# A change to a kernel

A Trainium2 kernel in raw Bass. Each change is traced through the code before it is run; then its result is given, and at the end why.

## The inputs

From the reference program:

~~~python
kernel_name = 'mk_vit_tower_d1_tok_img1024_r4_8557c3'
~~~

The reference program's inputs, by name, type and shape:

~~~text
x: float32 [64, 3, 64, 64]
L0_tok_W: float32 [256, 768]
L0_tok_b: float32 [256]
L0_tok_pos_emb: float32 [16, 256]
L0_attn_w_in: float32 [768, 256]
L0_attn_w_out: float32 [256, 256]
L0_attn_ln_gamma: float32 [256]
L0_attn_ln_beta: float32 [256]
L0_ffn_router_weight: float32 [8, 256]
L0_ffn_router_bias: float32 [8]
L0_ffn_gate_up_proj: float32 [8, 1024, 256]
L0_ffn_gate_up_proj_bias: float32 [8, 1024]
L0_ffn_down_proj: float32 [8, 256, 512]
L0_ffn_down_proj_bias: float32 [8, 256]
~~~

## The kernel

This version passes the check below. Parts that the changes do not touch are left out, as marked.

~~~python
from contextlib import ExitStack
import numpy as np
import concourse.bass as bass
from concourse import mybir
P = 128
ALU = mybir.AluOpType
ACT = mybir.ActivationFunctionType
AX = mybir.AxisListType.X
F32 = mybir.dt.float32
F32R = mybir.dt.float32r
BF16 = mybir.dt.bfloat16
IMAGES, CH, IMG, PS = 64, 3, 64, 16
GRID = IMG // PS
SEQ = GRID * GRID
TOK = IMAGES * SEQ
NT = TOK // P
HALF = TOK // 2
TPH = NT // 2
D = 256
DK = D // P
FEAT = CH * PS * PS
FK = FEAT // P
HEADS, DH = 16, 16
SCALE = 1.0 / 4.0
EXPERTS, INNER, TOPK = 8, 512, 4
IC = INNER // P
ALPHA, LIMIT = 1.702, 7.0
EPS = 1e-5
QKV = 5 * D
GU = DK * 2 * INNER
WCOLS = GU + IC * D
# ... lines 32 to 35 left out
C_ID, C_MASK, C_EVEN, C_ODD, C_COS, C_SIN, C_TRI = 0, 128, 160, 161, 162, 178, 194
C_COLS = C_TRI + EXPERTS * EXPERTS
def stages():
    def turn(t):
        return [("norm1", t), ("x1T", t)]
    def chunk(half, c, what):
        return [(kind, (half, c)) for kind in what]
# ... lines 43 to 101 stand in the diff
        def sem(name):
            return ctx.enter_context(nc.semaphore(name))
        banks = [ctx.enter_context(nc.psum_tensor(f"bank{i}", [P, 512], F32)) for i in range(RING)]
        scores = ctx.enter_context(nc.psum_tensor("scores", [P, 4, 512], F32))
        gate_ps, up_ps = [scores[:, 0, :], scores[:, 1, :]], [scores[:, 2, :], scores[:, 3, :]]
        y_ps = [banks[0], banks[1]]
        share_ps = [banks[2], banks[3]]
        const = sb("const", [P, C_COLS])
        ident = const[:, C_ID:C_ID + P]
        even, odd = const[:, C_EVEN:C_EVEN + 1], const[:, C_ODD:C_ODD + 1]
        sel = sb("sel", [P, EXPERTS, P], BF16)
        identb = sb("identb", [P, P], BF16)
        pos = sb("pos", [P, D])
        tokb = sb("tokb", [P, D])
# ... lines 116 to 121 left out
        bdown = sb("bdown", [EXPERTS, D])
# ... lines 123 to 125 left out
        bias = [sb(f"bias{i}", [P, 2 * IC]) for i in range(2)]
# ... lines 127 to 132 left out
        yacc = sb("yacc", [P, DK, TOK])
        wtok = yacc[:, :, 0:FK * D // DK].rearrange("p c (k n) -> p c k n", n=D)
        plain = [raw[1][:, 0:3 * DK * HALF], sb("plain_qk", [P, 3 * DK * HALF])[:]]
# ... lines 136 to 145 left out
        ah = halves[:, 0:2048].rearrange("p (b n) -> p b n", b=4)
        al = halves[:, 2048:4096].rearrange("p (b n) -> p b n", b=4)
# ... lines 148 to 150 left out
        e_sb = work[:, 0:2048].rearrange("p (b i y n) -> p b i y n", b=2, i=4, y=2)
# ... lines 152 to 156 left out
        den = sb("den", [P, 2, HEADS])
        rden = sb("rden", [P, 2, HEADS])
# ... lines 159 to 168 left out
        rank = sb("rank", [P, NT, EXPERTS])
        comb = sb("comb", [P, NT, EXPERTS])
        rest = sb("rest", [P, NT, EXPERTS])
        parts = sb("parts", [P, NT, 3, EXPERTS], BF16)
        cT = sb("cT", [P, TOK], BF16)
        flat_x1 = x1[0:EXPERTS].rearrange("p t n -> p (t n)")
        cTf = [flat_x1[:, 0:HALF], flat_x1[:, 3 * HALF:4 * HALF]]
        lgT = [flat_x1[:, HALF:2 * HALF], flat_x1[:, 2 * HALF:3 * HALF]]
        wtok_in, const_in, rows_in, wqkv_in, small_in = (sem(n) for n in ("wtok_in", "const_in", "rows_in",
                                                                         "wqkv_in", "small_in"))
        patch_in = [sem(f"patch_in{i}") for i in range(4)]
        raw_in = [sem(f"raw_in{i}") for i in range(2)]
        ready = sem("ring_ready")
        free = [sem(f"ring_free{i}") for i in range(RING)]
        chain, pchain, cz_ready = sem("dve_chain"), sem("pool_chain"), sem("cz_ready")
        wqh_ready, rwh_ready, rwl_ready = sem("wqh_ready"), sem("rwh_ready"), sem("rwl_ready")
        wql_ready = [sem(f"wql_ready{i}") for i in range(DK)]
        share_ready = sem("share_ready")
        identb_ready = sem("identb_ready")
        var_ready = [sem(f"var_ready{i}") for i in range(3)]
        rstd_ready = [sem(f"rstd_ready{i}") for i in range(3)]
# ... lines 190 to 196 stand in the diff
        s_done, m_done, a_done = sem("s_done"), sem("m_done"), sem("a_done")
# ... lines 198 to 210 stand in the diff
            sp.dma_start(wtok, A_wtok.rearrange("p (c k) n -> p c k n", c=DK)).then_inc(wtok_in, 16)
            sp.dma_start(patches[:, 0], A_x[0]).then_inc(patch_in[0], 16)
            sp.dma_start(patches[:, 1], A_x[1]).then_inc(patch_in[1], 16)
            sp.dma_start(pos[:], A_pos).then_inc(rows_in, 16)
            sp.dma_start(tokb[:], A_tokb.partition_broadcast(P)).then_inc(rows_in, 16)
            sp.dma_start(const[:], A_const).then_inc(const_in, 16)
# ... lines 217 to 219 left out
            for dst, src in ((rw, A_rw), (gamma, A_gamma.partition_broadcast(P)), (beta, A_beta.partition_broadcast(P)),
                             (rb, A_rb.partition_broadcast(P)), (wo, A_wo), (bdown, A_bdown), (sel, A_sel)):
                sp.dma_start(dst[:], src).then_inc(small_in, 16)
            for t in range(4, NT):
                arrived(sp, ("tok", t - 4))
# ... lines 225 to 229 left out
            sp.wait_ge(scored, TPH)
# ... lines 231 to 239 left out
            sp.wait_ge(out_done, 16 * NT)
# ... lines 241 to 243 left out
        def loop(eng, step, output):
# ... lines 245 to 251 left out
            for t in range(IC, NT):
# ... lines 253 to 257 left out
        def begins(it, p, slots):
            return isinstance(it, int) and it == 0 and p < slots
        def split_piece(it, p):
            k = p % (2 * IC) - 2
            if k < 0 or isinstance(it, int) and it == LAST and p >= 2 * IC:
                return None
            return it * 2 + p // (2 * IC) + 1, (p // (2 * IC) + 1) % 2, k
# ... lines 265 to 272 stand in the diff
                return nc.tensor.matmul(dst, wl, xhi, start=False, stop=last)
            def gate_up(it, p):
                s = p % 2
                e, half, m = (p // (2 * IC)) % 2, (p // IC) % 2, p % IC
                if p % (2 * IC) == 0:
# ... lines 278 to 280 left out
                for src, ps in ((0, gate_ps), (1, up_ps)):
                    if not begins(it, p, 2):
                        pe.wait_ge((gate_done, up_done)[src], it * PER + p - 1)
                    for c in range(DK):
                        col = c * 2 * INNER + src * INNER + m * P
                        last = split_product(ps[s], whi[e][:, col:col + P], wlo[e][:, col:col + P],
                                             xh[:, c, half * HALF:(half + 1) * HALF],
                                             xl[:, c, half * HALF:(half + 1) * HALF], c == 0, c == DK - 1)
                    last.then_inc(gu_ready, 1)
            def down(it, p):
                e, m, s = (p // (2 * IC)) % 2, p % IC, p % 4
                if p % (2 * IC) == 0:
                    n = (it * 2 + p // (2 * IC) + 1) * PIECES
# ... lines 294 to 308 stand in the diff
                if not begins(it, unit, 2):
                    pe.wait_ge(a_done, it * PER + (unit - 1) * IC)
                nc.tensor.matmul(share_ps[half][:], sel[:, bass.ds(it * 2 + unit // 2, 1)].rearrange("p e n -> p (e n)"),
                                 cT[:, half * HALF:(half + 1) * HALF], start=True, stop=True).then_inc(share_ready, 1)
            def step(it, p):
# ... lines 314 to 319 left out
            def output(t):
                job = ("out", t)
                claim(job)
                if t == 0:
                    pe.wait_ge(a_done, EXPERTS * 2 * IC - IC)
                    pe.wait_ge(y_added, EXPERTS * 2 * DK - DK)
                if t == TPH:
                    pe.wait_ge(a_done, EXPERTS * 2 * IC)
                    pe.wait_ge(y_added, EXPERTS * 2 * DK)
# ... lines 329 to 335 stand in the diff
                if kind == "tok":
                    if at == 0:
                        pe.wait_ge(wtok_in, 16)
                    pe.wait_ge(patch_in[at % 4], 16 * (at // 4 + 1))
                    for k in range(FK):
                        last = nc.tensor.matmul(bank(job)[:, 0:D], patches[:, at % 4, k, :], wtok[:, k // 3, k % 3, :],
                                                start=(k == 0), stop=(k == FK - 1))
                    last.then_inc(ready, 1)
                elif kind in ("x1T", "x2T", "yT"):
                    if kind == "x1T":
                        pe.wait_ge(x1_ready, at + 1)
                        src = x1[:, at]
                        if at == 0:
                            pe.wait_ge(const_in, 16)
                    elif kind == "x2T":
# ... lines 351 to 357 stand in the diff
                    last.then_inc(ready, 1)
                elif kind in ("q", "qs", "k", "ks"):
                    half, c = at
                    if kind == "q" and c == 0:
                        if half == 0:
# ... lines 363 to 365 left out
                        for t in range(half * TPH, half * TPH + TPH):
                            taken(pe, ("x1T", t))
                    col = ("q", "qs", "k", "ks").index(kind) * D + c * P
                    for k in range(DK):
                        last = split_product(bank(job)[:], wqh[:, k, col:col + P], wql[:, k, col:col + P],
                                             xh[:, k, half * HALF:(half + 1) * HALF],
                                             xl[:, k, half * HALF:(half + 1) * HALF], k == 0, k == DK - 1)
                    last.then_inc(ready, 1)
                elif kind == "v":
                    for k in range(DK):
                        a_h, a_l = xh[:, k, at * P:(at + 1) * P], xl[:, k, at * P:(at + 1) * P]
                        last = split_product(bank(job)[:, 0:D], a_h, a_l, wqh[:, k, 4 * D:5 * D],
                                             wql[:, k, 4 * D:5 * D], k == 0, k == DK - 1)
                    last.then_inc(ready, 1)
                elif kind == "scores":
                    half, i0 = at // TPH, at % TPH * P
                    if at % TPH == 0:
                        for c in range(DK):
                            taken(pe, ("q", (half, c)))
# ... lines 385 to 391 stand in the diff
                                rows = slice(32 * i, 32 * i + 32)
                                cols = slice(i0 + 32 * j, i0 + 32 * j + 32)
                                dst = scores[32 * j:32 * j + 32, i, c * 64:c * 64 + 64]
                                nc.tensor.matmul(dst, kr[rows, c, cols], qz[half][rows, c, :, cols],
                                                 start=True, stop=True)
                                dst = scores[32 * j:32 * j + 32, i, 128 + c * 64:128 + c * 64 + 64]
                                last = nc.tensor.matmul(dst, qn[half][rows, c, cols], kz[half][rows, c, :, cols],
                                                        start=True, stop=True)
                    last.then_inc(scored, 1)
                elif kind == "mix":
                    pe.wait_ge(p_ready, at + 1)
                    taken(pe, ("v", at))
                    for i in range(4):
                        for cs in range(4):
# ... lines 406 to 417 stand in the diff
                    taken(pe, ("yT", at))
                    for c in range(DK):
                        last = nc.tensor.matmul(bank(job)[:, 0:D], yt[:, at % 2, c, :], wo[:, c, :],
                                                start=(c == 0), stop=(c == DK - 1))
                    last.then_inc(ready, 1)
                elif kind == "logits":
# ... lines 424 to 426 left out
                    for t in range(at * TPH, at * TPH + TPH):
                        taken(pe, ("x2T", t))
                    for k in range(DK):
                        cols = slice(at * HALF, (at + 1) * HALF)
                        last = split_product(bank(job)[:], rwh[:, k], rwl[:, k], xh[:, k, cols], xl[:, k, cols],
                                             k == 0, k == DK - 1)
                    last.then_inc(ready, 1)
                elif kind == "lgT":
                    taken(pe, ("logits", at))
                    for i in range(TPH):
                        last = nc.tensor.transpose(bank(job)[:, i * EXPERTS:(i + 1) * EXPERTS],
                                                   lgT[at][:, i * P:(i + 1) * P], ident[0:EXPERTS, 0:EXPERTS])
                    last.then_inc(ready, 1)
                elif kind == "cT":
                    pe.wait_ge(parts_ready, at + 1)
                    if at == 0:
                        pe.wait_ge(identb_ready, 1)
                    for i in range(TPH):
                        last = nc.tensor.transpose(bank(job)[:].bitcast(BF16)[0:3 * EXPERTS, i * P:(i + 1) * P],
                                                   parts[:, at * TPH + i].rearrange("p a b -> p (a b)"), identb[:])
                    last.then_inc(ready, 1)
                elif kind == "cTf":
                    for i in range(TPH):
# ... lines 450 to 470 stand in the diff
                            taken(pe, ("x2T", t))
                    step(0, at)
            loop(pe, step, output)
        @block.scalar
        def _(act_eng):
            def split_high(slot, k):
                nc.scalar.copy(whi[slot][:, k * PIECE:(k + 1) * PIECE],
                               raw[slot][:, k * PIECE:(k + 1) * PIECE]).then_inc(whi_ready, 1)
            def step(it, p):
                n, s = it * PER + p, p % 2
                if not beyond(it, p):
                    act_eng.wait_ge(gate_done, n + 1)
                    if not begins(it, p, 2):
                        act_eng.wait_ge(s_done, n - 1)
                    nc.scalar.activation(tanh[:, s], gate[:, s], ACT.Tanh, scale=ALPHA / 2).then_inc(tanh_done, 1)
                if not beyond(it, p - 1):
                    act_eng.wait_ge(a_done, n)
                    if not begins(it, p - 1, 4):
                        act_eng.wait_ge(down_done, n - 4)
                    nc.scalar.copy(ah[:, (p - 1) % 4], act[:, 1 - s]).then_inc(ah_ready, 1)
                piece = split_piece(it, p)
                if piece:
                    expert, slot, k = piece
                    if k == 0:
                        act_eng.wait_ge(raw_in[slot], (it + (p // (2 * IC) + 1) // 2) * 16 + 16)
                        if not begins(it, p, 2 * IC):
                            act_eng.wait_ge(gu_ready, (expert - 1) * (2 * IC * 2))
                    if k == GU_PIECES and not begins(it, p, 2 * IC):
                        act_eng.wait_ge(down_done, (expert - 1) * (2 * IC))
                    split_high(slot, k)
            for kind, at in order:
                job = (kind, at)
                if kind == "wsplit":
                    if at == 0:
                        act_eng.wait_ge(wqkv_in, 16)
                    nc.scalar.copy(wqh[:, at], raw[1][:, at * QKV:(at + 1) * QKV]).then_inc(wqh_ready, 1)
                elif kind in ("x1T", "x2T"):
                    arrived(act_eng, job)
                    nc.scalar.copy(xh[:, :, at * P:(at + 1) * P],
                                   bank(job)[:, 0:D].rearrange("p (c n) -> p c n", c=DK))\
                        .then_inc(xhi_ready if kind == "x1T" else x2hi_ready, 1)
                elif kind == "q":
                    half, c = at
                    arrived(act_eng, job)
                    nc.scalar.copy(qn[half][:, c], bank(job)[:]).then_inc(freed(job), 1)
                elif kind == "k":
                    half, c = at
                    arrived(act_eng, job)
                    if c == 0 and half == 0:
                        act_eng.wait_ge(const_in, 16)
                    nc.scalar.activation(kz[half][:, c, 0], bank(job)[:], ACT.Copy, scale=even)
                    nc.scalar.activation(kz[half][:, c, 1], bank(job)[:], ACT.Copy, scale=odd)\
                        .then_inc(freed(job), 1)
# ... lines 524 to 534 stand in the diff
                elif kind == "yT":
                    arrived(act_eng, job)
                    if at >= 2:
                        arrived(act_eng, ("proj", at - 2))
                    nc.scalar.copy(yt[:, at % 2], bank(job)[:, 0:D].rearrange("p (c n) -> p c n", c=DK))\
                        .then_inc(freed(job), 1)
                elif kind == "split":
                    if at == 0:
                        act_eng.wait_ge(const_in, 16)
                        nc.scalar.copy(identb[:], ident).then_inc(identb_ready, 1)
                        act_eng.wait_ge(small_in, 16 * 7)
                        nc.scalar.copy(rwh[:], rw[:]).then_inc(rwh_ready, 1)
                        act_eng.wait_ge(raw_in[0], 16)
                    split_high(0, at)
                elif kind == "logits":
                    arrived(act_eng, job)
                    nc.scalar.copy(lgT[at], bank(job)[0:EXPERTS, :]).then_inc(freed(job), 1)
                elif kind == "router":
                    act_eng.wait_ge(lsub_ready, at + 1)
                    tiles = slice(at * TPH, (at + 1) * TPH)
                    nc.scalar.activation(ex[:, tiles], ex[:, tiles], ACT.Exp).then_inc(ex_ready, 1)
                elif kind == "cT":
                    arrived(act_eng, job)
                    act_eng.wait_ge(cz_ready, 1)
                    nc.scalar.copy(cT[0:3 * EXPERTS, at * HALF:(at + 1) * HALF],
                                   bank(job)[:].bitcast(BF16)[0:3 * EXPERTS, 0:HALF]).then_inc(freed(job), 1)
                elif kind == "step":
                    step(0, at)
            loop(act_eng, step, no_output)
        @block.gpsimd
        def _(pool):
            links = [0]
            def link(ins):
                links[0] += 1
                ins.then_inc(pchain, 1)
                pool.wait_ge(pchain, links[0])
# ... lines 571 to 580 left out
            def step(it, p):
# ... lines 582 to 598 left out
            nc.gpsimd.memset(cT[:], 0.0).then_inc(cz_ready, 1)
            for kind, at in order:
# ... lines 601 to 606 left out
                elif kind in ("qs", "ks"):
                    half, c = at
                    taken(pool, (kind[0], at))
                    taken(pool, (kind, at))
                    b = "qk".index(kind[0])
                    if half and kind == "ks" and c == 0:
                        pool.wait_ge(scored, TPH)
                    if kind == "qs":
                        link(nc.gpsimd.tensor_tensor(ropec[:, b], ropec[:, b], ropes[:, b], ALU.add))
                        nc.gpsimd.tensor_scalar(qz[half][:, c, 0], ropec[:, b], even, 1.0, ALU.mult, ALU.mult)
                        nc.gpsimd.tensor_scalar(qz[half][:, c, 1], ropec[:, b], odd, 1.0, ALU.mult, ALU.mult)\
# ... lines 618 to 623 stand in the diff
                    pool.wait_ge(zn_ready, at + 1)
                    link(nc.gpsimd.tensor_tensor(z[:, at % 2], z[:, at % 2], gamma[:], ALU.mult))
                    link(nc.gpsimd.tensor_tensor(z[:, at % 2], z[:, at % 2], beta[:], ALU.add))
                    nc.gpsimd.tensor_tensor(h[:, at], h[:, at], z[:, at % 2], ALU.add).then_inc(h1_ready, 1)
                elif kind == "spread3":
                    root(2, at)
                elif kind == "split":
                    if at == 0:
                        pool.wait_ge(rwh_ready, 1)
                        nc.gpsimd.tensor_tensor(rwl[:], rw[:], rwh[:].bitcast(F32), ALU.subtract)\
                            .then_inc(rwl_ready, 1)
                        pool.wait_ge(raw_in[0], 16)
                        split_bias(0)
                    pool.wait_ge(whi_ready, at + 1)
                    split_low(0, at)
                elif kind == "step":
                    step(0, at)
            loop(pool, step, no_output)
        @block.vector
        def _(dve):
            links = [0]
            def link(ins):
                links[0] += 1
                ins.then_inc(chain, 1)
                dve.wait_ge(chain, links[0])
            def spread(i, t, src):
                link(nc.vector.bn_stats(stat[:, i, t], src))
                link(nc.vector.bn_aggr(mv[:, i, t], stat[:, i, t]))
                nc.vector.tensor_scalar(ve[:, i, t], mv[:, i, t, 1:2], EPS, None, ALU.add).then_inc(var_ready[i], 1)
            def normal(i, t, dst, src):
                dve.wait_ge(rstd_ready[i], t + 1)
                return nc.vector.tensor_scalar(dst, src, mv[:, i, t, 0:1], rstd[:, i, t], ALU.subtract, ALU.mult)
            def table(col):
                return const[:, col:col + SEQ].unsqueeze(1).broadcast_to([P, HALF // SEQ, SEQ])
            def route(at):
# ... lines 659 to 663 left out
                nc.vector.tensor_tensor(x, l, m.unsqueeze(2).broadcast_to([P, TPH, EXPERTS]),
                                        ALU.subtract).then_inc(lsub_ready, 1)
                grid = [P, TPH, EXPERTS, EXPERTS]
                other, own = l.unsqueeze(2).broadcast_to(grid), l.unsqueeze(3).broadcast_to(grid)
                by_pair = above[:].rearrange("p (t a b) -> p t a b", t=TPH, a=EXPERTS)
                nc.vector.tensor_tensor(by_pair, other, own, ALU.is_gt)
                link(nc.vector.tensor_tensor(equal[:].rearrange("p (t a b) -> p t a b", t=TPH, a=EXPERTS), other, own,
                                             ALU.is_equal))
                before = const[:, C_TRI:C_COLS].unsqueeze(1).broadcast_to([P, TPH, EXPERTS * EXPERTS])
                flat = equal[:].rearrange("p (t n) -> p t n", t=TPH)
                link(nc.vector.tensor_tensor(flat, flat, before, ALU.mult))
                link(nc.vector.tensor_tensor(above[:], above[:], equal[:], ALU.add))
                link(nc.vector.tensor_reduce(k, by_pair, AX, ALU.add))
                link(nc.vector.tensor_scalar(k, k, TOPK - 0.5, None, ALU.is_lt))
                dve.wait_ge(ex_ready, at + 1)
                link(nc.vector.tensor_tensor(c, x, k, ALU.mult))
                link(nc.vector.tensor_reduce(m, c, AX, ALU.add))
                link(nc.vector.reciprocal(m, m))
                link(nc.vector.tensor_tensor(c, c, m.unsqueeze(2).broadcast_to([P, TPH, EXPERTS]), ALU.mult))
                link(nc.vector.tensor_copy(parts[:, tiles, 0], c))
                link(nc.vector.tensor_tensor(r, c, parts[:, tiles, 0], ALU.subtract))
                link(nc.vector.tensor_copy(parts[:, tiles, 1], r))
                link(nc.vector.tensor_tensor(r, r, parts[:, tiles, 1], ALU.subtract))
                nc.vector.tensor_copy(parts[:, tiles, 2], r).then_inc(parts_ready, 1)
            def add_up(it, unit):
                half = unit % 2
                n = it * (PER // IC) + unit
                dve.wait_ge(down_done, n * IC + IC)
# ... lines 692 to 701 stand in the diff
                    add_up(it, p // IC - 1)
                now, then = not beyond(it, p), not beyond(it, p - 1)
                b, m = bias[(p // (2 * IC)) % 2], p % IC
                if now:
                    if p % (2 * IC) == 0:
                        dve.wait_ge(bias_ready, it * 2 + p // (2 * IC) + 1)
                    dve.wait_ge(gu_ready, n * 2 + 1)
                    nc.vector.tensor_scalar(gate[:, s], gate_ps[s], b[:, m:m + 1], LIMIT, ALU.add, ALU.min)\
                        .then_inc(gate_done, 1)
                if then:
                    dve.wait_ge(s_done, n)
                    nc.vector.scalar_tensor_tensor(out=up[:, f], in0=up[:, f], scalar=1.0 - LIMIT, in1=gate[:, f],
                                                   op0=ALU.max, op1=ALU.mult).then_inc(m_done, 1)
# ... lines 715 to 720 left out
                if then:
# ... lines 722 to 724 left out
                    unit = (p - 1) // IC
                    dve.wait_ge(share_ready, it * (PER // IC) + unit + 1)
                    nc.vector.tensor_tensor(act[:, f], up[:, f], share_ps[unit % 2][:], ALU.mult).then_inc(a_done, 1)
                if now:
                    dve.wait_ge(tanh_done, n + 1)
                    nc.vector.scalar_tensor_tensor(out=gate[:, s], in0=tanh[:, s], scalar=1.0, in1=gate[:, s],
                                                   op0=ALU.add, op1=ALU.mult).then_inc(s_done, 1)
            def output(t):
                job = ("out", t)
                arrived(dve, job)
                nc.vector.tensor_tensor(h[:, t], bank(job)[:, 0:D], h[:, t], ALU.add).then_inc(freed(job), 1)
            dve.wait_ge(rows_in, 16 * 2)
            link(nc.vector.tensor_tensor(pos[:], pos[:], tokb[:], ALU.add))
            for kind, at in order:
                job = (kind, at)
                if kind == "tok":
                    arrived(dve, job)
                    nc.vector.tensor_tensor(h[:, at], bank(job)[:, 0:D], pos[:], ALU.add).then_inc(freed(job), 1)
# ... lines 743 to 746 left out
                elif kind == "wsplit" and at == 1:
# ... lines 748 to 750 left out
                elif kind in ("x1T", "x2T"):
                    dve.wait_ge(xhi_ready if kind == "x1T" else x2hi_ready, at + 1)
                    cols = slice(at * P, (at + 1) * P)
                    nc.vector.tensor_tensor(xl[:, :, cols], bank(job)[:, 0:D].rearrange("p (c n) -> p c n", c=DK),
                                            xh[:, :, cols].bitcast(F32), ALU.subtract).then_inc(freed(job), 1)
                elif kind in ("q", "qs", "k", "ks"):
                    half, c = at
                    if kind == "q" and half == 0 and c == 0:
# ... lines 759 to 765 stand in the diff
                    dst = (ropes if kind[1:] else ropec)[:, "qk".index(kind[0])]
                    nc.vector.tensor_tensor(dst.rearrange("p (b s) -> p b s", s=SEQ),
                                            bank(job)[:].rearrange("p (b s) -> p b s", s=SEQ),
                                            table(C_SIN if kind[1:] else C_COS), ALU.mult).then_inc(freed(job), 1)
# ... lines 770 to 797 stand in the diff
                        dve.wait_ge(h1_ready, at - 1)
                    nc.vector.tensor_tensor(z[:, at % 2], bank(job)[:, 0:D], x1[:, at], ALU.add)\
                        .then_inc(freed(job), 1)
                    taken(dve, job)
                    spread(1, at, z[:, at % 2])
                elif kind == "norm2":
                    normal(1, at, z[:, at % 2], z[:, at % 2]).then_inc(zn_ready, 1)
                elif kind == "spread3":
                    dve.wait_ge(h1_ready, at + 1)
                    spread(2, at, h[:, at])
                elif kind == "norm3":
                    if at >= 2:
                        arrived(dve, ("x2T", at - 2))
                    normal(2, at, x2[:, at % 2], h[:, at]).then_inc(x2_ready, 1)
                elif kind == "lgT":
                    if at == 0:
                        dve.wait_ge(small_in, 16 * 7)
                    arrived(dve, job)
                    nc.vector.tensor_tensor(lg[:, at * TPH:(at + 1) * TPH],
                                            bank(job)[:, 0:TPH * EXPERTS].rearrange("p (t e) -> p t e", t=TPH),
                                            rb[:].unsqueeze(1).broadcast_to([P, TPH, EXPERTS]), ALU.add)\
                        .then_inc(freed(job), 1)
                elif kind == "router":
                    route(at)
# ... lines 822 to 832 stand in the diff
                        dve.wait_ge(roped, 4 * 2)
                    step(0, at)
            loop(dve, step, output)
def constants():
    c = np.zeros((P, C_COLS), np.float32)
    c[:, C_ID:C_ID + P] = np.eye(P)
    p = np.arange(P)
    c[:, C_MASK:C_MASK + 32] = (p[:, None] % 32) // SEQ == np.arange(32)[None, :] // SEQ
    c[:, C_EVEN] = p // DH % 2 == 0
    c[:, C_ODD] = p // DH % 2 == 1
    i = np.arange(1, DH // 2 + 1, dtype=np.float32)
    theta = np.repeat(np.float32(1000.0) ** (np.float32(-2.0) * i / np.float32(DH)), 2)
    args = np.arange(1, SEQ + 1, dtype=np.float32)[:, None] * theta[None, :]
    sign = np.where(np.arange(DH) % 2 == 0, -1, 1).astype(np.float32)
# ... lines 847 to 851 left out
def kernel(x, L0_tok_W, L0_tok_b, L0_tok_pos_emb, L0_attn_w_in, L0_attn_w_out, L0_attn_ln_gamma, L0_attn_ln_beta,
# ... lines 853 to 857 left out
    def rows(w, chunks):
# ... lines 859 to 892 left out
~~~

## The check

Each version is built for the chip and then run in the instruction-level simulator with its race detector on. The run must end, and the outputs must be finite and agree with the reference within bounds. A version can fail by a data race, a semaphore race, a deadlock, NaN or inf, wrong values, a read of memory that it has not written, or a refusal by the build. The simulator fills memory that was never written with NaN and refuses most reads of bytes that still belong to an earlier tile. The race detector takes semaphore waits and drains, with what follows from them, as order. Queue order serves between TensorE's matmuls and transposes, except in the row-tile case below; on another engine it does not order a compute instruction's write after an earlier compute instruction's read, whatever the distance. It also counts as data races, when nothing orders them, two engines on one PSUM bank and 32-partition quadrant, reads included; two matmuls from different row tiles of one tiling mode into one bank and quadrant; and two Pool instructions in which different Q7 cores both read or both write the same 16 partitions, the cores being counted from each operand's start partition. A wait on an engine's compute instruction covers its earlier compute instructions. Most reads of SBUF or PSUM bytes last written under another tensor's name are refused, padding included.

## Change 1, to the kernel above

~~~diff
--- before.py
+++ after.py
@@ -43,59 +43,75 @@
     def values(half):
         return [("v", t) for t in range(half * TPH, half * TPH + TPH)]
     qq, kk = ("q", "qs"), ("k", "ks")
-    order = [("tok", 0), ("tok", 1)] + turn(0) + [("wsplit", 0), ("tok", 2)] + turn(1) + [("wsplit", 1), ("tok", 3)]
-    order += turn(2) + [("tok", 4)] + turn(3)
+    order = [("tok", 0), ("tok", 1), ("norm1", 0), ("tok", 2), ("wsplit", 0), ("norm1", 1), ("x1T", 0), ("tok", 3),
+             ("norm1", 2), ("x1T", 1), ("wsplit", 1), ("tok", 4), ("norm1", 3), ("x1T", 2), ("tok", 5), ("x1T", 3)]
     for c in range(DK):
         order += chunk(0, c, qq + kk)
-    order += values(0)
-    while_weights = {0: [("tok", 5)] + turn(4), 1: [("tok", 7)] + turn(6), 2: chunk(1, 0, qq), 3: chunk(1, 0, kk),
-                     4: values(1), 5: [("split", 0)], 6: [("logits", 0), ("split", 2)], 7: [("cT", 0), ("cTf", 0)]}
-    while_values = {0: [("tok", 6)] + turn(5), 1: turn(7), 2: chunk(1, 1, qq), 3: chunk(1, 1, kk),
-                    5: [("split", 1)], 6: [("lgT", 0), ("router", 0), ("split", 3), ("split", 4)],
-                    7: [("bias", (0, 0)), ("bias", (1, 0)), ("split", 5)]}
+    while_weights = {0: values(0) + turn(4), 1: [("tok", 7)] + turn(6), 2: chunk(1, 0, qq), 3: chunk(1, 0, kk),
+                     4: values(1), 5: [("logits", 0), ("split", 1)], 6: [("router", 0), ("split", 4)],
+                     7: [("cT", 0), ("cTf", 0)]}
+    before_mix = {0: [("tok", 6)] + turn(5), 1: turn(7), 2: chunk(1, 1, qq), 3: chunk(1, 1, kk), 4: [("split", 0)],
+                  5: [("lgT", 0), ("split", 2), ("split", 3)], 6: [("split", 5)]}
     for t in range(NT):
-        order += [("scores", t), ("mask", t)]
+        order += [("scores", t)]
         if t >= 2:
             order += [("spread3", t - 2)]
         if t >= 1:
             order += [("yT", t - 1)]
-        order += while_weights.get(t, [])
         if t >= 2:
             order += [("norm3", t - 2)]
+        order += [("mask", t)]
+        if t >= 2:
+            order += [("x2T", t - 2)]
+        order += while_weights.get(t, [])
         if t >= 1:
             order += [("proj", t - 1)]
-        order += [("mix", t)]
-        order += while_values.get(t, [])
+        order += [("den", t)] + before_mix.get(t, [])
         if t >= 1:
             order += [("norm2", t - 1)]
-        if t >= 2:
-            order += [("x2T", t - 2)]
+        order += [("mix", t)]
     last = NT - 1
     order += [("spread3", last - 1), ("yT", last), ("norm3", last - 1), ("step", 0), ("proj", last),
-              ("x2T", last - 1), ("step", 1), ("norm2", last), ("spread3", last), ("norm3", last), ("step", 2),
-              ("x2T", last), ("step", 3), ("logits", 1), ("lgT", 1), ("router", 1), ("step", 4), ("cT", 1),
-              ("cTf", 1), ("bias", (0, 1)), ("bias", (1, 1)), ("share1", 0), ("step", 5), ("step", 6), ("step", 7)]
+              ("x2T", last - 1), ("step", 1), ("norm2", last), ("step", 2), ("spread3", last), ("norm3", last),
+              ("step", 3), ("x2T", last), ("logits", 1), ("step", 4), ("lgT", 1), ("router", 1), ("cT", 1), ("step", 5),
+              ("share1", 0), ("cTf", 1), ("step", 6), ("step", 7)]
     return order
+def tensor_stages(order):
+    order = [s for s in order if s != ("cT", 1)]
+    at = order.index(("step", 5)) + 1
+    return order[:at] + [("cT", 1)] + order[at:]
 RELEASES = {"tok": 1, "x1T": 1, "q": 2, "qs": 1, "k": 2, "ks": 1, "v": 1, "yT": 1, "proj": 1, "x2T": 1, "logits": 1,
-            "lgT": 1, "cT": 1, "cTf": 1, "bias": 1, "out": 1}
+            "lgT": 1, "cT": 1, "cTf": 1, "mix": 4, "out": 1}
 RING = 4
 LAG = 3
 def build(nc, A_x, A_wtok, A_tokb, A_pos, A_wqkv, A_wo, A_gamma, A_beta, A_rw, A_rb, A_wffn, A_bdown, A_const,
           A_sel, out):
     order = stages()
+    pe_order = tensor_stages(order)
     sums = [s for s in order if s[0] in ("qs", "ks")]
-    jobs = [s for s in order if s[0] in RELEASES] + [("out", t) for t in range(NT)]
-    number = {job: n for n, job in enumerate(jobs)}
-    overlapped = {s for s in order[order.index(("step", 0)):] if s[0] in RELEASES}
-    place, through, former, total, latest = {}, {}, {}, [0] * RING, [None] * RING
-    for n, job in enumerate(jobs):
-        b = RING - 1 if job in overlapped else job[1] % RING if job[0] == "out" else n % RING
-        if job[0] == "out" and job[1] < TPH:
-            b = 2
-        former[job] = latest[b]
-        total[b] += RELEASES[job[0]]
-        place[job], through[job], latest[b] = b, total[b], job
-    last_job = [[s for s in jobs if s[0] != "out" and place[s] == b][-1] for b in range(RING)]
+    jobs = [s for s in pe_order if s[0] in RELEASES]
+    overlapped = {s for s in pe_order[pe_order.index(("step", 0)):] if s[0] in RELEASES}
+    outputs = [("out", t) for t in range(NT)]
+    number = {job: n for n, job in enumerate(jobs + outputs)}
+    place, through, before, total = {}, {}, {}, [0] * RING
+    turn = 0
+    def put(job, used):
+        place[job] = used
+        before[job] = {b: total[b] for b in used}
+        for b in used:
+            total[b] += RELEASES[job[0]] // len(used)
+        through[job] = {b: total[b] for b in used}
+    for job in jobs:
+        if job[0] == "mix":
+            put(job, [0, 1, 2, 3])
+        elif job in overlapped:
+            put(job, [RING - 1])
+        else:
+            put(job, [turn % RING])
+            turn += 1
+    experts_from = list(total)
+    for job in outputs:
+        put(job, [2 if job[1] < TPH else job[1] % RING])
     with ExitStack() as ctx:
         def sb(name, shape, dt=F32):
             return ctx.enter_context(nc.sbuf_tensor(name, shape, dt))
@@ -190,7 +206,7 @@
         x1_ready, xhi_ready, x2_ready, x2hi_ready = sem("x1_ready"), sem("xhi_ready"), sem("x2_ready"), sem("x2hi_ready")
         roped = sem("roped")
         scored, exped, p_ready, den_ready = sem("scored"), sem("exped"), sem("p_ready"), sem("den_ready")
-        mixed, y_ready, zn_ready, h1_ready = sem("mixed"), sem("y_ready"), sem("zn_ready"), sem("h1_ready")
+        plain_ready, zn_ready, h1_ready = sem("plain_ready"), sem("zn_ready"), sem("h1_ready")
         lsub_ready, ex_ready, parts_ready = sem("lsub_ready"), sem("ex_ready"), sem("parts_ready")
         whi_ready, wlo_ready, bias_ready = sem("whi_ready"), sem("wlo_ready"), sem("bias_ready")
         gu_ready, gate_done, up_done, tanh_done = sem("gu_ready"), sem("gate_done"), sem("up_done"), sem("tanh_done")
@@ -198,13 +214,14 @@
         ah_ready, al_ready, down_done, y_added = sem("ah_ready"), sem("al_ready"), sem("down_done"), sem("y_added")
         out_done = sem("out_done")
         def bank(job):
-            return banks[place[job]]
+            return banks[place[job][0]]
         def arrived(eng, job):
             eng.wait_ge(ready, number[job] + 1)
         def freed(job):
-            return free[place[job]]
+            return free[place[job][0]]
         def taken(eng, job):
-            eng.wait_ge(freed(job), through[job])
+            for b in place[job]:
+                eng.wait_ge(free[b], through[job][b])
         block = ctx.enter_context(nc.Block())
         @block.sync
         def _(sp):
@@ -265,8 +282,9 @@
         @block.tensor
         def _(pe):
             def claim(job):
-                if former[job]:
-                    taken(pe, former[job])
+                for b in place[job]:
+                    if before[job][b]:
+                        pe.wait_ge(free[b], before[job][b])
             def split_product(dst, wh, wl, xhi, xlo, first, last):
                 nc.tensor.matmul(dst, wh, xhi, start=first, stop=False)
                 nc.tensor.matmul(dst, wh, xlo, start=False, stop=False)
@@ -294,15 +312,20 @@
                     pe.wait_ge(whi_ready, n)
                     pe.wait_ge(wlo_ready, n)
                 if begins(it, p, 1):
-                    taken(pe, last_job[0])
-                    taken(pe, last_job[1])
+                    pe.wait_ge(free[0], experts_from[0])
+                    pe.wait_ge(free[1], experts_from[1])
+                biased = m == 0 and begins(it, p, 2 * IC)
+                if biased:
+                    taken(pe, ("cTf", p // IC))
                 pe.wait_ge(al_ready, it * PER + p + 1)
                 for c in range(DK):
                     if m == 0 and not begins(it, p, 1):
                         pe.wait_ge(y_added, it * (PER // IC * DK) + (p // IC - 1) * DK + c + 1)
+                    if biased:
+                        nc.tensor.matmul(y_ps[c][:], bdown[:, c * P:(c + 1) * P], cTf[p // IC], start=True, stop=False)
                     col = GU + m * D + c * P
                     last = split_product(y_ps[c][:], whi[e][:, col:col + P], wlo[e][:, col:col + P],
-                                         ah[:, s], al[:, s], m == 0, m == IC - 1)
+                                         ah[:, s], al[:, s], m == 0 and not biased, m == IC - 1)
                 last.then_inc(down_done, 1)
             def share(it, unit):
                 half = unit % 2
@@ -329,7 +352,7 @@
                 for c in range(DK):
                     last = nc.tensor.transpose(bank(job)[:, c * P:(c + 1) * P], yacc[:, c, t * P:(t + 1) * P], ident)
                 last.then_inc(ready, 1)
-            for kind, at in order:
+            for kind, at in pe_order:
                 job = (kind, at)
                 if kind in RELEASES:
                     claim(job)
@@ -351,7 +374,7 @@
                         pe.wait_ge(x2_ready, at + 1)
                         src = x2[:, at % 2]
                     else:
-                        pe.wait_ge(y_ready, 4 * (at + 1))
+                        taken(pe, ("mix", at))
                         src = yn[:, at % 2]
                     for c in range(DK):
                         last = nc.tensor.transpose(bank(job)[:, c * P:(c + 1) * P], src[:, c * P:(c + 1) * P], ident)
@@ -385,7 +408,7 @@
                             taken(pe, ("k", (half, c)))
                         pe.wait_ge(roped, 4 * (half + 1))
                     if at >= 1:
-                        pe.wait_ge(y_ready, 4 * at)
+                        pe.wait_ge(exped, at)
                     for c in range(DK):
                         for j in range(4):
                             for i in range(4):
@@ -406,12 +429,12 @@
                             head = (cs // 2) * 8 + i * 2 + cs % 2
                             for j in range(4):
                                 rows = slice(32 * j, 32 * j + 32)
-                                col = 256 + (i * 4 + cs) * DH
-                                last = nc.tensor.matmul(scores[rows, j, col:col + DH],
+                                col = (i * 4 + cs) * DH
+                                last = nc.tensor.matmul(banks[j][rows, col:col + DH],
                                                         p_sb[rows, at % 2, i, cs * 32:cs * 32 + 32],
                                                         v[rows, at % TPH, head * DH:(head + 1) * DH],
                                                         start=True, stop=True)
-                    last.then_inc(mixed, 1)
+                    last.then_inc(ready, 1)
                 elif kind == "proj":
                     if at == 0:
                         pe.wait_ge(small_in, 16 * 7)
@@ -450,21 +473,16 @@
                         last = nc.tensor.transpose(bank(job)[0:EXPERTS, i * P:(i + 1) * P],
                                                    comb[:, at * TPH + i], ident)
                     last.then_inc(ready, 1)
-                elif kind == "bias":
-                    c, half = at
-                    taken(pe, ("cTf", half))
-                    nc.tensor.matmul(bank(job)[:], bdown[:, c * P:(c + 1) * P], cTf[half],
-                                     start=True, stop=True).then_inc(ready, 1)
                 elif kind == "share1":
                     taken(pe, ("cT", 1))
-                    taken(pe, last_job[3])
+                    pe.wait_ge(free[3], experts_from[3])
                     share(0, 1)
                 elif kind == "step":
                     if at == 0:
-                        pe.wait_ge(y_ready, 4 * NT)
+                        pe.wait_ge(exped, NT)
                         taken(pe, ("cT", 0))
                         pe.wait_ge(cz_ready, 1)
-                        taken(pe, last_job[2])
+                        pe.wait_ge(free[2], experts_from[2])
                         share(0, 0)
                     if at == IC:
                         for t in range(TPH, NT):
@@ -524,11 +542,12 @@
                 elif kind == "v":
                     arrived(act_eng, job)
                     if at == TPH:
-                        act_eng.wait_ge(mixed, TPH)
+                        arrived(act_eng, ("mix", TPH - 1))
                     nc.scalar.copy(v[:, at % TPH], bank(job)[:, 0:D]).then_inc(freed(job), 1)
                 elif kind == "scores":
                     act_eng.wait_ge(scored, at + 1)
                     if at >= 2:
+                        act_eng.wait_ge(p_ready, at - 1)
                         act_eng.wait_ge(den_ready, at - 1)
                     nc.scalar.activation(e_sb[:, at % 2], scores[:, :, 0:256].rearrange("p i (y n) -> p i y n", y=2),
                                          ACT.Exp, scale=SCALE).then_inc(exped, 1)
@@ -618,6 +637,13 @@
                             .then_inc(roped, 1)
                     else:
                         nc.gpsimd.tensor_tensor(kr[:, c], ropec[:, b], ropes[:, b], ALU.add).then_inc(roped, 1)
+                elif kind == "mask":
+                    pool.wait_ge(exped, at + 1)
+                    if at == 0:
+                        pool.wait_ge(const_in, 16)
+                    plain = e_sb[:, at % 2, :, 1].rearrange("p i (g n) -> p i g n", n=32)
+                    same = const[:, C_MASK:C_MASK + 32].unsqueeze(1).unsqueeze(1).broadcast_to([P, 4, 4, 32])
+                    nc.gpsimd.tensor_tensor(plain, plain, same, ALU.mult).then_inc(plain_ready, 1)
                 elif kind == "proj":
                     root(1, at)
                 elif kind == "norm2":
@@ -692,10 +718,11 @@
                 if not begins(it, unit, 2):
                     dve.wait_ge(y_added, n * DK)
                 for c in range(DK):
+                    dst = yacc[:, c, half * HALF:(half + 1) * HALF]
                     if begins(it, unit, 2):
-                        taken(dve, ("bias", (c, half)))
-                    dst = yacc[:, c, half * HALF:(half + 1) * HALF]
-                    nc.vector.tensor_tensor(dst, y_ps[c][:], dst, ALU.add).then_inc(y_added, 1)
+                        nc.vector.tensor_copy(dst, y_ps[c][:]).then_inc(y_added, 1)
+                    else:
+                        nc.vector.tensor_tensor(dst, y_ps[c][:], dst, ALU.add).then_inc(y_added, 1)
             def step(it, p):
                 n, s, f = it * PER + p, p % 2, (p - 1) % 2
                 if p % IC == LAG and not beyond(it, p - IC):
@@ -759,7 +786,7 @@
                         dve.wait_ge(const_in, 16)
                     arrived(dve, job)
                     if kind in "qk":
-                        dve.wait_ge(freed(job), through[job] - 1)
+                        dve.wait_ge(freed(job), through[job][place[job][0]] - 1)
                     earlier = [n for n, s in enumerate(sums[0:sums.index((kind[0] + "s", at))]) if s[0][0] == kind[0]]
                     if earlier:
                         dve.wait_ge(roped, earlier[-1] + 1)
@@ -770,28 +797,31 @@
                 elif kind == "mask":
                     b = at % 2
                     if at >= 2:
-                        dve.wait_ge(mixed, at - 1)
+                        arrived(dve, ("mix", at - 2))
                     dve.wait_ge(exped, at + 1)
                     same = const[:, C_MASK:C_MASK + 32].unsqueeze(1).unsqueeze(1).broadcast_to([P, 4, 4, 32])
                     nc.vector.tensor_tensor(p_sb[:, b].rearrange("p i (g n) -> p i g n", n=32),
                                             e_sb[:, b, :, 0].rearrange("p i (g n) -> p i g n", n=32),
                                             same, ALU.mult).then_inc(p_ready, 1)
+                elif kind == "den":
+                    b = at % 2
+                    dve.wait_ge(plain_ready, at + 1)
                     plain = e_sb[:, b, :, 1].rearrange("p i (g n) -> p i g n", n=32)
-                    link(nc.vector.tensor_tensor(plain, plain, same, ALU.mult))
-                    link(nc.vector.tensor_reduce(den[:, b].rearrange("p (i g) -> p i g", g=4), plain, AX, ALU.add))
-                    nc.vector.reciprocal(rden[:, b], den[:, b]).then_inc(den_ready, 1)
+                    nc.vector.tensor_reduce(den[:, b].rearrange("p (i g) -> p i g", g=4), plain, AX, ALU.add)\
+                        .then_inc(den_ready, 1)
+                    dve.wait_ge(den_ready, at + 1)
+                    link(nc.vector.reciprocal(rden[:, b], den[:, b]))
                 elif kind == "mix":
                     b = at % 2
-                    dve.wait_ge(mixed, at + 1)
-                    dve.wait_ge(den_ready, at + 1)
+                    arrived(dve, job)
                     if at >= 2:
                         arrived(dve, ("yT", at - 2))
                     for j in range(4):
                         rows = slice(32 * j, 32 * j + 32)
                         nc.vector.tensor_tensor(yn[rows, b].rearrange("p (g n) -> p g n", n=DH),
-                                                scores[rows, j, 256:512].rearrange("p (g n) -> p g n", n=DH),
+                                                banks[j][rows, 0:D].rearrange("p (g n) -> p g n", n=DH),
                                                 rden[rows, b].unsqueeze(2).broadcast_to([32, HEADS, DH]),
-                                                ALU.mult).then_inc(y_ready, 1)
+                                                ALU.mult).then_inc(free[j], 1)
                 elif kind == "proj":
                     arrived(dve, job)
                     if at >= 2:
@@ -822,11 +852,6 @@
                 elif kind == "cTf":
                     arrived(dve, job)
                     nc.vector.tensor_copy(cTf[at], bank(job)[0:EXPERTS, :])\
-                        .then_inc(freed(job), 1)
-                elif kind == "bias":
-                    c, half = at
-                    arrived(dve, job)
-                    nc.vector.tensor_copy(yacc[:, c, half * HALF:(half + 1) * HALF], bank(job)[:])\
                         .then_inc(freed(job), 1)
                 elif kind == "step":
                     if at == 0:
~~~

### Trace

1. Hunks in order.
 - Stage order: `wsplit`, `norm1`, `tok` and `values` move. `den` becomes its own stage, `bias` stages go, and the tail becomes `... ("cT", 1), ("step", 5), ("share1", 0), ("cTf", 1), ("step", 6), ("step", 7)`. `tensor_stages` moves `("cT", 1)` behind step 5 for TensorE.
 - `RELEASES` gains `mix` with 4 and loses `bias`. `place`, `through` and `before` become per-bank; `experts_from = list(total)` replaces `last_job`.
 - Semaphores: `mixed` and `y_ready` go, `plain_ready` comes.
 - `bank`, `freed`, `taken`, `claim` follow the new maps.
 - `down` adds a bias matmul at the start of y_ps; `add_up` copies in the first two units.
 - yT, scores, mix, share1 and step waits on TensorE change; mix output moves from `scores` to `banks[j]`.
 - ScalarE: waits for v and exp. GpSimd: new `mask` multiply. VectorE: mask, den and mix rearranged; the bias copy goes.

2. Ring counts. `put` adds `RELEASES // len(used)`. A mix takes [0, 1, 2, 3], so 4 // 4 = 1 per bank, and VectorE gives `.then_inc(free[j], 1)` for j = 0..3. The sums agree. For q and k, 2 // 1 = 2, with ScalarE's and VectorE's increments; VectorE waits `through[job][place[job][0]] - 1`, so these two are ordered. `number` follows `pe_order`, and each kind in `RELEASES` has one `then_inc(ready, 1)` on TensorE, mix included. `ready` is therefore consistent.

3. Can mix t claim four banks while an earlier job's release sits behind it? At t = 0 the jobs ahead are v 0..3, x1T 4, tok 6 and x1T 5. ScalarE releases v; VectorE releases the others before its own mix 0. At t = 5 they include yT 4, x2T 3, logits 0, proj 4 and lgT 0, all placed before `("mix", 5)` in every engine's list. At t = 7, cT 0 and cTf 0 stand in `while_weights[7]`, ahead of mix 7. No cycle appears there.

4. Mix in PSUM. `banks[j][rows, col:col + DH]` with rows 32j: row tile j alone writes bank j, so no two row tiles share a bank. Columns run to (3·4+3)·16+16 = 256 of 512. VectorE reads after `arrived(dve, job)`. Is the operand legal? It has one PSUM input, with rden in SBUF. Yes.

5. Scores may now be overwritten after `pe.wait_ge(exped, at)`. Only the exp reads columns 0:256, and mix has left that tensor. That order is closed by the exp's own increment.

6. e_sb in slot b. Exp t writes after `p_ready` t-1 and `den_ready` t-1, meaning mask t-2 and den t-2 have finished. den t-2 itself waited `plain_ready` t-1, so GpSimd's in-place multiply is covered as well. GpSimd and VectorE touch different y planes. GpSimd's operands are SBUF, start at partition 0, and its const read waits `const_in`; the Trainium skill's ban on GpSimd in PSUM is not touched.

7. den and rden. The reduce increments `den_ready`, VectorE waits `den_ready` at + 1, and the reciprocal is linked. The rden write at t follows mix t-2's reads: VectorE has since passed `arrived` for proj t-1, behind TensorE's `taken(pe, ("mix", t-2))` in yT t-2. Ordered. p_sb at t is guarded by `arrived(dve, ("mix", at - 2))`; yn by yT t-2.

8. Moved preludes. `split` runs 0 (t=4), 1, 2, 3 (t=5), 4, 5 (t=6), keeping `whi_ready, at + 1` in sequence. logits 0 at t = 5 follows x2T 3, issued earlier in the same trip. v at TPH waits mix 3, which lies one trip back. kr is rewritten in trip 3 after `scored` reaches TPH = 4, and scores 3 opens that trip. These hold.

9. Bias in the expert phase. For unit 0, `biased` is true at p = 0 and p = 4 with m = 0; `taken(pe, ("cTf", 0))` or `("cTf", 1)` precedes. The bias matmul has start=True and the split product has start false. `tensor_copy` then writes yacc without reading it. Values are right, provided that step 7's down(4) follows cTf 1, which it does in the list. The body of `step` on TensorE is left out, so the down lag is read from VectorE's `LAG` only.

10. Tail, TensorE list. After removing and reinserting cT 1: step 0, proj 7, x2T 6, step 1, step 2, step 3, x2T 7, logits 1, step 4, lgT 1, step 5, cT 1, share1, cTf 1, step 6, step 7. Everything in `RELEASES` from step 0 is in `overlapped`, hence `put(job, [RING - 1])`: bank 3. Those are proj 7, x2T 6, x2T 7, logits 1, lgT 1, cT 1 and cTf 1, seven jobs of one release each. With B for bank 3's total before step 0, through is B+1 ... B+6 for cT 1 and B+7 for cTf 1.

11. What does share1 wait for? `pe.wait_ge(free[3], experts_from[3])`. `experts_from = list(total)` is taken after the whole loop over `jobs`, so it contains cTf 1: the value is B+7. When TensorE reaches share1, bank 3 can have at most B+6. The seventh increment is VectorE's `nc.vector.tensor_copy(cTf[at], bank(job)[0:EXPERTS, :]).then_inc(freed(job), 1)`, after `arrived(dve, job)`, which needs TensorE's cTf 1 transposes. Those stand behind share1 on TensorE's own queue.

12. Could another increment make up B+7? `free[3]` is also raised by out jobs with t ≥ TPH odd, but these lie in `output`, after the expert loop. `add_up` raises `y_added`, not free. No printed increment reaches it. A wait in a TensorE stream blocks later instructions of that stream, so the transposes never issue. In the old order cTf 1 stood before share1, and the wait was met.

13. Consequences: `share_ready` stays at 1. VectorE's step 5 waits `share_ready` ≥ unit + 1 = 2 for p - 1 = 4 (unit 1), so VectorE stalls too and would not reach cTf 1 anyway. ScalarE and GpSimd then starve.

14. Banks 0, 1 and 2: `experts_from[0..2]` count jobs before step 0 only, and step 0 waits on bank 2 after `exped` NT; yT 7 is in the list before it. Those are met. Only bank 3 carries overlapped jobs.

15. Weighing. No earlier race or unwritten read was found in steps 2 to 9. The wait at share1 for B+7, with the transposes that its last increment needs issued only behind it on the same queue, holds on every schedule. The forecast is a hang: TensorE stops at share1 for ever.

Verdict before the run: it deadlocks (chance of passing: 3 in 100).

### Result

The version deadlocked.

~~~text
DeadlockException: Deadlock detected!
simulate(): machine quiescent with 51 timeline(s) still parked — deadlock:
  core 0 I-1786: parked on SemWait { wait: SyncWait { sync_type: semaphore, id: 115, ant_name: Some("ring_free3"), wait_mode: sem_ge_imm, wait_value: Some(33), wait_reg: None }, receive_overhead_ns: 29 }
  core 0 I-1807: parked on Devi
~~~

## Trying a fix

Step 11 found it: I-1786's `ring_free3` wait for 33 is share1's B+7, so B is 26 and at most 32 can arrive. The second entry is cut. A repair can put cTf 1, after cT 1, ahead of share1 on TensorE and ahead of VectorE's step 5, which needs `share_ready` 2.

~~~diff
--- before.py
+++ after.py
@@ -74,11 +74,11 @@
     order += [("spread3", last - 1), ("yT", last), ("norm3", last - 1), ("step", 0), ("proj", last),
               ("x2T", last - 1), ("step", 1), ("norm2", last), ("step", 2), ("spread3", last), ("norm3", last),
-              ("step", 3), ("x2T", last), ("logits", 1), ("step", 4), ("lgT", 1), ("router", 1), ("cT", 1), ("step", 5),
-              ("share1", 0), ("cTf", 1), ("step", 6), ("step", 7)]
+              ("step", 3), ("x2T", last), ("logits", 1), ("step", 4), ("lgT", 1), ("router", 1), ("cT", 1), ("cTf", 1),
+              ("step", 5), ("share1", 0), ("step", 6), ("step", 7)]
     return order
 def tensor_stages(order):
-    order = [s for s in order if s != ("cT", 1)]
+    order = [s for s in order if s not in (("cT", 1), ("cTf", 1))]
     at = order.index(("step", 5)) + 1
-    return order[:at] + [("cT", 1)] + order[at:]
+    return order[:at] + [("cT", 1), ("cTf", 1)] + order[at:]
 RELEASES = {"tok": 1, "x1T": 1, "q": 2, "qs": 1, "k": 2, "ks": 1, "v": 1, "yT": 1, "proj": 1, "x2T": 1, "logits": 1,
             "lgT": 1, "cT": 1, "cTf": 1, "mix": 4, "out": 1}
~~~

TensorE now runs step 5, cT 1, cTf 1, share1. cT 1 keeps its `parts_ready` wait ahead of cTf 1, and VectorE's copy raises bank 3 to 33 before its own step 5. The new risk is that VectorE waits for TensorE's step 5, whose left-out body likely needs only results of VectorE's steps up to 4. A fault in the reordered attention stages could still have been hidden. Passing is more likely than not. Chance of passing: 84 in 100.

The patched version gave wrong values.

~~~text
output 0 (64, 16, 256): relative error 3.777e-01 (under 2e-2 is asked for); farthest at (32, 2, 244): 5.631497859954834 for -2.0514917373657227
~~~

### A second try, on top of the first

The first fault is gone: the run now ends, and a second fault shows. The farthest element, (32, 2, 244), is token 32 · 16 + 2 = 514, the third token of half 1. `add_up` copies only where `begins(it, unit, 2)` is true, which needs a Python integer `it`. Unit 0 is added at step 7, in the prelude, but unit 1 only at step 11, inside `loop`. Expressions such as `(p // (2 * IC)) % 2` suggest a rotated loop, likely with a register `it` from p = 8. Then unit 1 takes `tensor_tensor` and adds what early data left in `yacc`. The old bias copy had initialised that half. The change removed it, so half 1 must be initialised again before unit 1 adds to it, here by VectorE zeroing it. Old bias stages wrote there after step 4, so `cTf` 1 is a fitting place.

~~~diff
--- before.py
+++ after.py
@@ -716,9 +716,9 @@
                 n = it * (PER // IC) + unit
                 dve.wait_ge(down_done, n * IC + IC)
-                if not begins(it, unit, 2):
+                if not begins(it, unit, 1):
                     dve.wait_ge(y_added, n * DK)
                 for c in range(DK):
                     dst = yacc[:, c, half * HALF:(half + 1) * HALF]
-                    if begins(it, unit, 2):
+                    if begins(it, unit, 1):
                         nc.vector.tensor_copy(dst, y_ps[c][:]).then_inc(y_added, 1)
                     else:
@@ -852,4 +852,6 @@
                 elif kind == "cTf":
                     arrived(dve, job)
+                    if at == 1:
+                        nc.vector.memset(yacc[:, :, HALF:TOK], 0.0)
                     nc.vector.tensor_copy(cTf[at], bank(job)[0:EXPERTS, :])\
                         .then_inc(freed(job), 1)
~~~

Unit 0 still copies; unit 1 adds to zeros whether `it` is an integer or a register. Its wait for `y_added` 2 is met by unit 0's copies, which follow the memset on VectorE, so that order is covered. No semaphore count changes. The risk is the left-out TensorE lag: if `down` for p = 4 ran inside the loop, `biased` would be false and half 1 would lack its bias. With LAG 3 it falls in step 7, so passing is likely. Chance of passing: 83 in 100.

The patched version passed the check.

The run confirms that the deadlock is gone and that half 1 comes out right; the patched version was not run on a chip. Both patches cure their faults. The register `it` was a guess at left-out lines, but an integer 0 would have copied already. The memset is extra work, VectorE's `cTf` 1 copy now waits behind TensorE's step 5, and the memset could likely stand earlier. No run tested the hunks of the last patch alone. If `it` is a register at unit 1, putting 1 for 2 in the two tests of `add_up` alters nothing, and the memset alone is the cure.

## Why change 1 failed

Two rules decide the case. The first is that a queue blocked on a wait cannot issue the instruction that would meet it. It comes from the code: share1 waited for a total over all ring jobs. Before the change share1 waited for `last_job[3]`, and every job counted there was listed ahead of it. A chip would hang too (not run); the Trainium skill's page "Debugging Trainium Hangs" lists unsatisfiable semaphore waits as a cause.

The second rule is that a Python test such as `begins` is settled while the kernel is built. It cannot single out the first trip of a loop whose counter is a register. It may give a first use a form of its own only where that use is traced with an integer `it`, as unit 0 of `add_up` is. Code traced with a register must be right on every trip. Before the change both cases ended in the same `tensor_tensor` add, and the bias copies had filled `yacc`, so the test chose only a wait. The change made it choose between a copy and an add. That unit 1 lies in such a loop rests on left-out lines; the runs fit it.

The trace in hindsight. The forecast of a deadlock was right. Steps 10 and 11 decided it, and step 13 rightly found the second cycle through `share_ready`, which the patched version lacks.

The wrong values were missed. Step 1's "`add_up` copies in the first two units" holds for unit 0 only, as the second run bears out, and so step 9's "Values are right" fails for half 1.

Step 12 is false in "out jobs with t ≥ TPH odd": `job[1] % RING` sends only out 7 to bank 3, out 5 going to bank 1. The conclusion stands, since outputs follow the expert loop.

Two slips change nothing. Step 6's "GpSimd and VectorE touch different y planes" is true of the mask stage only: VectorE's den reduces plane 1, which `plain_ready` orders. Step 9's "For unit 0" should read iteration 0, since p = 4 is unit 1.

Step 9 rests on left-out lines for the down lag on TensorE. The passing run fits its reading, and it reported no race in the lines of steps 4 to 7, which the patches leave alone.

To carry over. When a stage moves past a wait whose value is a total over all jobs, recount which increments can arrive before that wait on its queue. Then check that the engine giving the last increment is not itself held by something behind the wait. Where a first-time case replaces an initialisation, check that its test can still be true at the place where the first use is traced.
